# A change to a kernel

A Trainium2 kernel in raw Bass. Each change is traced through the code before it is run; then its result is given, and at the end why.

## The inputs

From the reference program:

~~~python
kernel_name = 'mk_gnn_ffn_d4_gnn_r8_5af5a5'
~~~

The reference program's inputs, by name, type and shape:

~~~text
x: float32 [1250, 512]
src: int32 [20000]
dst: int32 [20000]
edge_attr_4: float32 [20000, 4]
L0_gnn_W: float32 [512, 512]
L0_gnn_b: float32 [512]
L0_ffn_gate_w: float32 [8, 512]
L0_ffn_gate_b: float32 [8]
L0_ffn_w1: float32 [8, 512, 2048]
L0_ffn_b1: float32 [8, 2048]
L0_ffn_w2: float32 [8, 2048, 512]
L0_ffn_b2: float32 [8, 512]
L1_gnn_W: float32 [512, 512]
L1_gnn_W_edge: float32 [4, 512]
L1_gnn_att_src: float32 [4, 128]
L1_gnn_att_dst: float32 [4, 128]
L1_gnn_att_edge: float32 [4, 128]
L1_gnn_bias: float32 [512]
L1_gnn_gamma: float32 [512]
L1_gnn_beta: float32 [512]
L1_ffn_Wr: float32 [512, 8]
L1_ffn_br: float32 [8]
L1_ffn_W1: float32 [8, 512, 256]
L1_ffn_b1: float32 [8, 256]
L1_ffn_W2: float32 [8, 256, 512]
L1_ffn_b2: float32 [8, 512]
L2_gnn_W1: float32 [512, 1024]
L2_gnn_att_src1: float32 [4, 256]
L2_gnn_att_dst1: float32 [4, 256]
L2_gnn_b1: float32 [1024]
L2_gnn_W2: float32 [1024, 1024]
L2_gnn_att_src2: float32 [4, 256]
L2_gnn_att_dst2: float32 [4, 256]
L2_gnn_b2: float32 [1024]
L2_gnn_fcW: float32 [1024, 512]
L2_gnn_fcb: float32 [512]
L2_ffn_gfc1_w: float32 [512, 512]
L2_ffn_gfc1_b: float32 [512]
L2_ffn_gfc2_w: float32 [8, 512]
L2_ffn_gfc2_b: float32 [8]
L2_ffn_W1: float32 [256, 512]
L2_ffn_b1: float32 [256]
L2_ffn_W2: float32 [512, 256]
L2_ffn_b2: float32 [512]
L2_ffn_ln_g: float32 [512]
L2_ffn_ln_b: float32 [512]
L2_ffn_tv_W1: float32 [8, 256, 512]
L2_ffn_tv_b1: float32 [8, 256]
L2_ffn_tv_W2: float32 [8, 512, 256]
L2_ffn_tv_b2: float32 [8, 512]
L2_ffn_tv_ln_g: float32 [8, 512]
L2_ffn_tv_ln_b: float32 [8, 512]
L3_gnn_W_self: float32 [512, 512]
L3_gnn_W_neigh: float32 [512, 512]
L3_gnn_bias: float32 [512]
L3_gnn_gamma: float32 [512]
L3_gnn_beta: float32 [512]
L3_ffn_W_router: float32 [512, 32]
L3_ffn_b_router: float32 [32]
L3_ffn_W_up: float32 [8, 512, 1365]
L3_ffn_b_up: float32 [8, 1365]
L3_ffn_W_down: float32 [32, 1365, 512]
L3_ffn_b_down: float32 [32, 512]
~~~

## The kernel

This version passes the check below. Parts that the changes do not touch are left out, as marked.

~~~python
import math
from contextlib import ExitStack
import concourse.bass as bass
from concourse import mybir
F32 = mybir.dt.float32
BF16 = mybir.dt.bfloat16
F16 = mybir.dt.float16
I32 = mybir.dt.int32
U32 = mybir.dt.uint32
ALU = mybir.AluOpType
ACT = mybir.ActivationFunctionType
AX = mybir.AxisListType.X
ds = bass.ds
N, D, E = 1250, 512, 20000
TP, NT = 125, 10
KC = D // 128
EC = E // TP
BLK, CH = 512, 4
# ... lines 19 to 26 left out
    def up(self, k=1):
        self.count += k
        return self.sem, k
    def at(self, n):
        assert n > 0
        return self.sem, self.base + n
# ... lines 33 to 37 left out
    def keep(self, name, shape, dt=F32):
# ... lines 39 to 45 left out
    def sb(self, name, shape, dt=F32):
# ... lines 47 to 79 left out
class Norm:
# ... lines 81 to 155 left out
    def act_copy(self, k):
# ... lines 157 to 161 left out
        act.activation(self.tile(k), pt, ACT.Copy).then_inc(*self.copied.up())
# ... lines 163 to 182 left out
def prepare(g, edges, x, src, dst, edge_attr, W_edge, att_edge, W0, b0):
    nc = g.nc
    dve, pe, pool, sp, act = nc.vector, nc.tensor, nc.gpsimd, nc.sync, nc.scalar
# ... lines 186 to 199 left out
    g.PS = g.ctx.enter_context(nc.psum_tensor("psum", [128, 8, 512], F32))
    with Stage(g) as s:
# ... lines 202 to 239 left out
        evac, one, mm, kept = s.sig("rows_made"), s.sig("onehots"), s.sig("summed"), s.sig("added")
# ... lines 241 to 323 left out
        def pe_counts(j):
            u = j % 2
            pe.wait_ge(*target_hot.at(j + 1))
            for w, (a, b) in enumerate(SPANS):
                if j:
                    pe.wait_ge(*kept.at(3 * (j - 1) + w + 1))
# ... lines 330 to 452 left out
        def dve_counts():
# ... lines 454 to 458 left out
            dve.wait_ge(*kept.at(3 * NB))
# ... lines 460 to 522 left out
        def act_take(k):
            act.wait_ge(*norm.used.at(k + 1))
            act.activation(H[:, k, :], g.PS[0:TP, 2 + k % 2, :], ACT.Copy).then_inc(*evac.up())
        def act_totals(j):
            b = act.value_load(g.blk_tile[0:1, j:j + 1], min_val=0, max_val=NT - 1)
            for w, (x0, x1) in enumerate(SPANS):
                act.wait_ge(*mm.at(3 * j + w + 1))
                act.activation(row(C, b)[:, x0:x1], g.PS[0:TP, TOTAL + w, 0:x1 - x0], ACT.Copy).then_inc(*kept.up())
        def act_program():
            act.wait_ge(*src_in.at(32))
            act.activation(E8[:, :, 0], srci[:], ACT.Copy)
            act.activation(E8[:, :, 2:6], ea[:], ACT.Copy).then_inc(*attributes.up())
# ... lines 535 to 546 left out
            for i in range(NT):
                n = NT - 1 - i
                for k in range(3):
                    m = min(4, NT - 4 * k)
                    act.wait_ge(*turned.at(3 * i + k + 1))
                    act.activation(CT[0:TP, 4 * k:4 * k + m, n * TP:(n + 1) * TP],
                                   g.PS[0:TP, 3 * (i % 2) + k, 0:m * 128].rearrange("p (a b) -> p a b", b=128)[:, :, 0:TP],
                                   ACT.Copy).then_inc(*cc.up())
# ... lines 555 to 559 left out
class Router:
# ... lines 561 to 566 left out
        self.at = list(range(NT))
# ... lines 568 to 573 left out
        sp = self.g.nc.sync
# ... lines 575 to 600 left out
    def act_softmax(self):
        act = self.g.nc.scalar
        act.wait_ge(*self.shifted.at(1))
        act.activation(self.L[:], self.L[:], ACT.Exp).then_inc(*self.exped.up())
# ... lines 605 to 614 left out
    def slots(self, count, keep, WT=None, choice=None):
        s, ne = self.s, self.ne
        self.count, self.kept = count, keep
        self.at = [2 * (t % (NT // 2)) + t // (NT // 2) for t in range(NT)]
# ... lines 619 to 624 left out
    def pe_slots(self):
# ... lines 626 to 632 left out
        for k, (first, second) in enumerate(((self.val, self.rval), (self.idf, self.rid))):
            pe.transpose(g.PS[0:self.count, k, 0:ne], first[0:ne, :], g.ident[0:ne, 0:ne])
# ... lines 635 to 637 left out
    def dve_slots(self):
        dve, step, g, ne, v = self.g.nc.vector, Chain(self.g.nc.vector, self.v), self.g, self.ne, self.v
        WT, ix, val, idf, n = self.WT, self.ix, self.val, self.idf, self.kept
# ... lines 641 to 670 left out
class Search:
    SHIFTS = (26, 22, 18, 14, 10, 6, 2, 0)
    VALUES = 6
    def __init__(self, g, s, rt, count, keep, weights_room, places_room):
# ... lines 675 to 687 left out
        self.first = s.sb("not_first_tile", [TP, 2 * ne, NT])
# ... lines 689 to 709 left out
    def dve_constants(self):
        dve, g, ne, step = self.g.nc.vector, self.g, self.ne, Chain(self.g.nc.vector, self.v)
        dve.memset(self.first[:], 1.0).then_inc(*self.v.up())
        dve.tensor_scalar(self.tri[:], g.iota_tp[0:TP, :], g.pcol[0:TP, 0:1], None, ALU.is_gt).then_inc(*self.v.up())
        step(dve.tensor_copy(self.part[:, 0:1], g.pcol[:]))
        dve.memset(self.first[:, :, 0:1], 0.0).then_inc(*self.v.up())
# ... lines 716 to 767 left out
    def act_program(self):
        act, g = self.g.nc.scalar, self.g
        act.wait_ge(*self.ready.at(1))
        act.activation(self.wide[:, 0:5], self.rt.L[:, 0:5, :, None].to_broadcast([TP, 5, self.ne, 16]),
                       ACT.Copy).then_inc(*self.widened[0].up())
        act.wait_ge(*self.turned.at(1))
        act.activation(self.WT[:, 0:2, :], g.PS[:, 0:2, 0:2 * TP], ACT.Copy).then_inc(*self.part_in.up())
# ... lines 775 to 808 left out
    def dve_places(self):
# ... lines 810 to 824 left out
        step(dve.tensor_tensor_scan(self.cum[:].rearrange(flat), self.first[:].rearrange(flat),
# ... lines 826 to 881 left out
class FoldAttention:
    def __init__(self, g, s, layers):
# ... lines 884 to 889 left out
        WD = max(layer[0].shape[1] for layer in layers)
# ... lines 891 to 897 left out
        sp = self.g.nc.sync
# ... lines 899 to 902 left out
        sp, (layer, c, W, WA) = self.g.nc.sync, self.chunks[n]
# ... lines 904 to 919 left out
def ffn0(g, gate_w, gate_b, w1, b1, w2, b2, attention_weights):
    nc = g.nc
    dve, pe, act, sp, pool = nc.vector, nc.tensor, nc.scalar, nc.sync, nc.gpsimd
# ... lines 923 to 926 left out
    with Stage(g) as s:
# ... lines 928 to 940 left out
        biases, kept = s.sig("biases_loaded"), s.sig("x_to_y")
# ... lines 942 to 955 left out
        def sp_program():
# ... lines 957 to 962 left out
            dma_rows(sp, g.Y.rearrange("(t p) d -> p t d", p=TP), g.X, kept)
# ... lines 964 to 989 left out
        def pool_program():
# ... lines 991 to 996 left out
            pool.wait_ge(*kept.at(32))
# ... lines 998 to 1158 left out
def gnn1(g, W, bias, gamma, beta):
    NH, DH = 4, D // 4
# ... lines 1161 to 1172 left out
def gnn1_tables(g, s, ACC, AM, cst, constants_in, W, bias, gamma, beta, NH, DH):
    nc = g.nc
    dve, pe, act, sp = nc.vector, nc.tensor, nc.scalar, nc.sync
# ... lines 1176 to 1180 left out
    targets_stored, kept = s.sig("records_loaded"), s.sig("tile_added")
# ... lines 1182 to 1224 left out
    def act_program():
        act.wait_ge(*targets_turned.at(1))
        act.activation(drow[:], g.PS[0:HC, 7, 0:256].rearrange("c (h p) -> c h p", h=2),
                       ACT.Copy).then_inc(*targets_copied.up())
# ... lines 1229 to 1233 left out
        for t in range(NT):
# ... lines 1235 to 1238 left out
            if t >= 3:
                act.wait_ge(*stored[u].at(32 * (t // 3)))
                act.wait_ge(*kept.at(t - 2))
            act.activation(by_head(tb[u][:, 0:HW])[:, :, 0:DH], g.PS[0:TP, 2 + u, :].rearrange("p (h c) -> p h c", c=DH),
                           ACT.Copy).then_inc(*heads.up())
    def dve_program():
# ... lines 1245 to 1253 left out
        for t in range(NT):
# ... lines 1255 to 1265 left out
            dve.tensor_copy(ACC[:, t, :], tb[u][:, 0:HW]).then_inc(*kept.up())
# ... lines 1267 to 1279 left out
def gnn1_blocks(g, s, ACC, AM, NH, DH):
    nc = g.nc
    dve, pe, act, pool, sp = nc.vector, nc.tensor, nc.scalar, nc.gpsimd, nc.sync
# ... lines 1283 to 1292 left out
    al, ex = [s.sb(f"al{u}", [128, CH, NH]) for u in range(2)], [s.sb(f"ex{u}", [128, CH, NH]) for u in range(2)]
# ... lines 1294 to 1346 left out
    def dve_largest(j):
        dve.wait_ge(*spread.at(j + 1))
        dve.wait_ge(*onehot.at(3 * (j + 1)))
        for h in range(NH):
            dve.tensor_tensor_reduce(junk[:, h, :], mb[:], bank(h), 1.0, NEG, ALU.add, ALU.max,
                                     qm[:, h:h + 1]).then_inc(*top.up())
# ... lines 1353 to 1381 left out
    def dve_program():
# ... lines 1383 to 1387 left out
        for j in range(NB):
            tiles[j] = tile_of(dve, j)
            dve_largest(j)
# ... lines 1391 to 1450 left out
    def act_rows(j):
# ... lines 1452 to 1454 left out
        act.activation(qT[j % 2][:], g.PS[0:3 * N4, 4, 0:128], ACT.Copy).then_inc(*rowsT.up())
    def act_rescale(j):
# ... lines 1457 to 1461 left out
        act.activation(r[j % 3][:], rise[:], ACT.Exp, scale=-1.0).then_inc(*scale.up())
    def act_weights(j):
        act.wait_ge(*alpha.at(j + 1))
        act.activation(ex[j % 2][:], al[j % 2][:], ACT.Exp).then_inc(*expd.up())
        act.wait_ge(*expd.at(j + 1))
        for c in range(CH):
            heads = hg[j % RING][:, c, 0:HW].rearrange("p (h c) -> p h c", c=DH + 1)
            for h in range(NH):
                ins = act.activation(heads[:, h, :], heads[:, h, :], ACT.Copy, scale=ex[j % 2][:, c, h:h + 1])
# ... lines 1471 to 1536 left out
def ffn1(g, Wr, br, W1, b1, W2, b2):
    nc = g.nc
    dve, pe, act, sp, pool = nc.vector, nc.tensor, nc.scalar, nc.sync, nc.gpsimd
# ... lines 1540 to 1542 left out
    with Stage(g) as s:
        XT, XN = s.sb("XT", [128, KC, N]), s.sb("XN", [TP, NT, D])
# ... lines 1545 to 1548 left out
        before, cum = s.sb("before", [TP, NE, NT]), s.sb("cum", [TP, NE, NT])
# ... lines 1550 to 1565 left out
        up, up_in, ht, relu = s.sig("up_done"), s.sig("bias_added"), s.sig("turned"), s.sig("activated")
# ... lines 1567 to 1666 left out
        def act_program():
            rt.norm.act_program()
            act.wait_ge(*shifted.at(1))
            act.activation(top[:], top[:], ACT.Exp).then_inc(*exped.up())
            for j in range(SB + 2):
                if j < SB:
# ... lines 1673 to 1675 left out
                    act.activation(xT[j % 2][:].rearrange("p c n -> p (c n)"), g.PS[:, j % 2, :],
                                   ACT.Copy).then_inc(*xt_in.up())
# ... lines 1678 to 1713 left out
            for e in range(NE - 1):
                step(dve.scalar_tensor_tensor(blkb[:], blkf[:], cblk[0:1, e:e + 1], blkb[:], ALU.is_ge, ALU.add))
            step(dve.tensor_copy(blk[:], blkb[:]))
            dve.nop().then_inc(*experts.up())
            dve.wait_ge(*exped.at(1))
            step(dve.reciprocal(gate[:], top[:]))
            step(dve.tensor_tensor(gate[:], gate[:], top[:], ALU.mult))
        def dve_up(j):
            u = j % 2
            e = dve.value_load(blk[0:1, j:j + 1], min_val=0, max_val=NE - 1)
            dve.wait_ge(*up.at(j + 1))
            if j >= 2:
                dve.wait_ge(*ht.at(j - 1))
            dve.tensor_tensor(h[u][:], g.PS[:, 2 + u, 0:F], row(b1b, e), ALU.add).then_inc(*up_in.up())
        def dve_down(j):
            u = j % 2
            e = dve.value_load(blk[0:1, j:j + 1], min_val=0, max_val=NE - 1)
            dve.wait_ge(*down.at(j + 1))
            if j >= 2:
                dve.wait_ge(*stored[u].at(16 * (j // 2)))
            dve.tensor_tensor(y[u][:], g.PS[:, 6 + u, :], row(b2b, e), ALU.add).then_inc(*down_in.up())
        def dve_program():
            rt.dve_logits()
            dve_places()
            dve.wait_ge(*biases.at(32))
            for j in range(SB + 2):
                if 1 <= j <= SB:
                    dve_up(j - 1)
                if j >= 2:
                    dve_down(j - 2)
            for t in range(NT):
                dve.wait_ge(*gathered[t % YR].at(16 * (t // YR + 1)))
                dve.scalar_tensor_tensor(g.X[:, t, :], yt[t % YR][:], gate[:, t:t + 1], g.X[:, t, :],
                                         ALU.mult, ALU.add).then_inc(*added.up())
                dve.wait_ge(*added.at(t + 1))
                tile_statistics(g, t)
        sp_program()
        pool_program()
        pe_program()
        act_program()
        dve_program()
def gnn2(g, W1, b1, W2, b2, fcW, fcb):
    nc = g.nc
    dve, pe, act, sp, pool = nc.vector, nc.tensor, nc.scalar, nc.sync, nc.gpsimd
    NH, WD = 4, W1.shape[1]
    C8, DH, HK = WD // 128, WD // 4, 4 * NT
    PS = g.PS
    flat = PS[:].rearrange("p b n -> p (b n)")
    where = [0, 5 * 512 - N]
    cuts = [((0, 512), (512, 1024), (1024, N)), ((N - 1024, N - 512), (N - 512, N), (0, N - 1024))]
    pieces = ((0, 512), (512, 1024), (1024, N))
    with Stage(g) as s:
        HH, XO = s.sb("HH", [TP, NT, WD]), s.sb("XO", [128, C8, N])
        MKF = s.sb("MK", [128, 5, N])
        MK = MKF[:].rearrange("p a n -> p (a n)").bitcast(BF16).rearrange("p (t n) -> p t n", t=NT)
        ct, psum, RD = [MKF[:, u, :] for u in range(3)], MKF[0:TP, 3, :], MKF[:, 4, :]
        z = [g.X[:].rearrange("p t d -> p (t d)")[:, u * N:(u + 1) * N] for u in range(4)]
        RR = [s.sb(f"rows{u}", [128, N]) for u in range(4)]
        Wt = s.sb("W", [128, C8, WD])
        fcT = Wt[:, 0:4, :].rearrange("p a n -> p (a n)").rearrange("p (c n) -> p c n", n=D)
        fb, bc, br = s.sb("fcb", [TP, D]), s.sb("biases", [128, 2 * C8]), s.sb("bias_rows", [2 * C8, 128])
        R8, RT, RDs = s.sb("R8", [8, N]), s.sb("RT", [2 * NT, TP]), s.sb("RDs", [NT, TP])
        ASD, AS2 = s.sb("ASD", [TP, NT, 8]), s.sb("AS2", [TP, NT, NH])
        MX, AB = s.sb("MX", [TP, NH, NT]), s.sb("AB", [TP, NH, 2, NT])
        junk, den = s.sb("junk", [TP, N], BF16), s.sb("den", [TP, NT])
        v, w_in, b_in = s.sig("dve_steps"), s.sig("weights_loaded"), s.sig("biases_loaded")
        f_in = s.sig("router_loaded")
        bT, bc_in = s.sig("b1_turned"), s.sig("b1_copied")
        mask_in, kept, x_in = s.sig("mask_loaded"), s.sig("x_to_y"), s.sig("y_to_x")
        as_rows, as_copied, as_stored = s.sig("as_rows"), s.sig("as_rows_copied"), s.sig("as_rows_stored")
        as_spread = [s.sig(f"as_row_spread{h}") for h in range(NH)]
        cols, cols_in = s.sig("as_columns"), s.sig("as_columns_copied")
        head_max, ab = s.sig("head_max"), s.sig("ab_ready")
        abT, ab_copied, ab_stored = s.sig("ab_turned"), s.sig("ab_copied"), s.sig("ab_stored")
        ab_in = [s.sig(f"ab_spread{u}") for u in range(2)]
        linear, hh = s.sig("linear_done"), s.sig("hh_copied")
        ct_in = [s.sig(f"counts_loaded{u}") for u in range(3)]
        lin, mx, ex, pm = s.sig("lin"), s.sig("mx"), s.sig("ex"), s.sig("pm")
        mm, half, raw, sm = s.sig("mm"), s.sig("half_done"), s.sig("raw_copied"), s.sig("summed")
        dens, rden, rdT, rd_copied = s.sig("dens"), s.sig("rden"), s.sig("rden_turned"), s.sig("rden_copied")
# ... lines 1794 to 1800 stand in the diff
            h, k = divmod(n, NT)
            return h * (NT - 1) + max(k, 1)
        def sp_mask(l):
            sp.dma_start(MK, g.MASK.rearrange("(t p) n -> p t n", p=128)).then_inc(*mask_in.up(16))
        def sp_counts(n):
            if n >= 3:
                sp.wait_ge(*pm.at(n - 2))
            k = n % NT
            sp.dma_start(ct[n % 3], g.CT[k * 128:(k + 1) * 128, :]).then_inc(*ct_in[n % 3].up(16))
        def sp_program():
            for l, b in enumerate((b1, b2)):
                sp.dma_start(br[l * C8:(l + 1) * C8, :], b.rearrange("(c p) -> c p", p=128)).then_inc(*b_in.up(16))
            sp_mask(0)
            sp.dma_start(Wt[:, 0:KC, :], rows_of(W1)).then_inc(*w_in.up(16))
            sp.dma_start(fb[:], bcast(fcb, TP)).then_inc(*f_in.up(16))
# ... lines 1816 to 1823 stand in the diff
                        if l == 0:
                            sp.dma_start(Wt[:], rows_of(W2)).then_inc(*w_in.up(16))
                        else:
                            sp.dma_start(fcT, rows_of(fcW)).then_inc(*w_in.up(16))
                if l == 0:
                    sp.wait_ge(*pm.at(HK))
                    sp.wait_ge(*scaled.at(2 * NH))
                    sp_mask(1)
            sp.wait_ge(*mm.at(2 * HK))
            sp.wait_ge(*sm.at(adds(2 * HK - 1)))
            dma_rows(sp, g.X, g.Y.rearrange("(t p) d -> p t d", p=TP), x_in)
        def pool_spread_head(l, h):
            n = l * NH + h
            if h < 2:
                pool.wait_ge(*head_max.at(l * HK + (2 * h + 2) * NT))
            else:
                pool.wait_ge(*mx.at((n - 1) * NT))
                pool.wait_ge(*lin.at((n - 1) * NT))
            for j in range(2):
                row = 8 + 2 * h + j
                pool.dma_start(RR[2 * (h % 2) + j][:], bcast(g.ROWS[row, :], 128)).then_inc(*ab_in[h % 2].up(16))
        def pool_weights(l, h):
            n = l * NH + h
            pool.wait_ge(*rd_copied.at(n + 1))
            pool.dma_start(g.ROWS[16 + h, :].rearrange("(t n) -> t n", n=TP), RDs[:]).then_inc(*rd_stored.up(16))
            pool.wait_ge(*rd_stored.at(16 * (n + 1)))
            if h:
                pool.wait_ge(*scaled.at(2 * n))
            pool.dma_start(RD, bcast(g.ROWS[16 + h, :], 128)).then_inc(*rd_in.up(16))
        def pool_program():
            for l in range(2):
                pool.wait_ge(*as_copied.at(l + 1))
                pool.dma_start(g.ROWS[0:8, :], R8[:]).then_inc(*as_stored.up(16))
                pool.wait_ge(*as_stored.at(16 * (l + 1)))
                if l:
                    pool.wait_ge(*mx.at(HK))
                    pool.wait_ge(*lin.at(HK))
                for h in range(NH):
                    pool.dma_start(RR[h][:], bcast(g.ROWS[h, :], 128)).then_inc(*as_spread[h].up(16))
                for h in range(NH):
                    n = l * NH + h
                    pool.wait_ge(*ab_copied.at(n + 1))
                    pool.dma_start(g.ROWS[8 + 2 * h:10 + 2 * h, :].rearrange("j (t n) -> (j t) n", n=TP),
                                   RT[:]).then_inc(*ab_stored.up(16))
                    pool.wait_ge(*ab_stored.at(16 * (n + 1)))
                    if h == 1:
                        pool_spread_head(l, 0)
                pool_spread_head(l, 1)
                pool_weights(l, 0)
                pool_spread_head(l, 2)
                pool_weights(l, 1)
                pool_spread_head(l, 3)
                pool_weights(l, 2)
                pool_weights(l, 3)
        def pe_rows(l):
            if l == 0:
                pe.wait_ge(*norm.copied.at(NT))
            else:
                pe.wait_ge(*rd_copied.at(NH))
                pe.wait_ge(*relu.at(2 * NH - 2))
            for c in range(kc(l)):
                if l and c == C8 - 2:
                    pe.wait_ge(*relu.at(2 * NH))
                for w, (x0, x1) in enumerate(pieces):
                    ins = pe.matmul(PS[0:8, 5 + w, 0:x1 - x0], (g.WA1, g.WA2)[l][:, c, :], XO[:, c, x0:x1],
                                    start=(c == 0), stop=(c == kc(l) - 1))
            ins.then_inc(*as_rows.up())
        def pe_columns(l):
            pe.wait_ge(*as_copied.at(l + 1))
            for t in range(NT):
                ins = pe.transpose(PS[0:TP, 1, 8 * t:8 * t + 8], R8[:, t * TP:(t + 1) * TP], g.ident[0:8, 0:8])
            ins.then_inc(*cols.up())
        def pe_ab(l, h):
            n = l * NH + h
# ... lines 1898 to 1904 stand in the diff
            if l:
                pe.wait_ge(*raw.at(2 * NH))
            for t in range(NT):
                for w in range(2):
                    i = 2 * t + w
                    if i >= 3:
                        pe.wait_ge(*hh.at(2 * NT * l + i - 2))
                    for c in range(kc(l)):
                        ins = pe.matmul(PS[0:TP, 2 + i % 3, :], XO[:, c, t * TP:(t + 1) * TP],
                                        Wt[:, c, w * 512:(w + 1) * 512], start=(c == 0), stop=(c == kc(l) - 1))
                    ins.then_inc(*linear.up())
                for h in ab_after[l].get(t, ()):
                    pe_ab(l, h)
        def pe_piece(n, c, i):
            h, k = divmod(n % HK, NT)
            x0, x1 = cuts[c][i]
            at = where[c] + x0
            return pe.matmul(flat[:, at:at + x1 - x0], HH[:, k, h * DH + c * 128:h * DH + c * 128 + 128],
                             z[n % 4][:, x0:x1], start=(k == 0 and i < 2), stop=(k == NT - 1 or i == 2),
                             skip_group_check=True)
        def pe_dens(i):
            pe.wait_ge(*sm.at((NT - 1) * (i + 1)))
            for t in range(NT):
                ins = pe.matmul(PS[0:TP, 5, t:t + 1], psum[:, t * TP:(t + 1) * TP], g.ones[0:TP, 0:1],
                                start=True, stop=True)
            ins.then_inc(*dens.up())
        def pe_rden(i):
            pe.wait_ge(*rden.at(i + 1))
            if i:
                pe.wait_ge(*rd_copied.at(i))
# ... lines 1935 to 1941 stand in the diff
                    pe_dens(i - 1)
                for k in range(NT):
                    n = l * HK + h * NT + k
                    pe.wait_ge(*pm.at(n + 1))
                    if k == 0:
                        for c in range(2):
                            if i:
                                pe.wait_ge(*raw.at(2 * i - 1 + c))
                            pe_piece(n, c, 0)
                            pe_piece(n, c, 1)
                        pe.matmul(PS[:, 2, :], g.zeros[0:1, 0:128], g.zeros[0:1, :], start=True, stop=True)
                        pe_piece(n, 0, 2)
                        pe_piece(n, 1, 2).then_inc(*mm.up())
                    else:
                        pe_piece(n, 0, 0)
                        pe_piece(n, 0, 1)
                        pe_piece(n, 0, 2)
                        ins = pe_piece(n, 1, 2)
                        if k == NT - 1:
                            ins.then_inc(*half.up())
                        pe_piece(n, 1, 0)
# ... lines 1963 to 1968 stand in the diff
            pe.wait_ge(*w_in.at(48))
            pe.wait_ge(*raw.at(4 * NH))
            for t0 in range(0, NT, 4):
                tiles = range(t0, min(t0 + 4, NT))
                for c0, c1 in ((0, C8 - 2), (C8 - 2, C8)):
                    pe.wait_ge(*relu.at(4 * NH - 2 if c0 == 0 else 4 * NH))
                    for t in tiles:
                        if t >= 4 and c0 == 0:
                            pe.wait_ge(*fc_in.at(t - 3))
                        for c in range(c0, c1):
                            ins = pe.matmul(PS[0:TP, t % 4, :], XO[:, c, t * TP:(t + 1) * TP], fcT[:, c, :],
                                            start=(c == 0), stop=(c == C8 - 1))
                        if c1 == C8:
                            ins.then_inc(*fc.up())
        def pe_program():
            for k in range(NT):
                norm.pe_turn(k)
            pe.wait_ge(*b_in.at(32))
            pe.transpose(PS[:, 2, 0:2 * C8], br[:], g.ident[0:2 * C8, 0:2 * C8]).then_inc(*bT.up())
            pe.wait_ge(*bc_in.at(1))
            for l in range(2):
                pe_rows(l)
                if l:
                    pe.wait_ge(*raw.at(2 * NH))
                pe_columns(l)
                pe_linear(l)
                pe_attention(l)
            pe_fc()
        def act_ab(l, h):
            n = l * NH + h
# ... lines 1999 to 2005 stand in the diff
                    i = 2 * t + w
                    act.wait_ge(*linear.at(2 * NT * l + i + 1))
# ... lines 2008 to 2013 stand in the diff
                act.wait_ge(*ab_in[h % 2].at(64 * l + 32 * (h // 2 + 1)))
            if n >= 4:
                act.wait_ge(*mm.at(n - 3))
                act.wait_ge(*sm.at(adds(n - 4)))
            act.activation(z[n % 4], RR[2 * (h % 2) + 1][0:TP, :], ACT.Identity,
                           bias=AS2[:, k, h:h + 1]).then_inc(*lin.up())
        def act_raw(i):
            h = i % NH
            for c in range(2):
                act.wait_ge(*(half.at(i + 1) if c == 0 else mm.at(NT * (i + 1))))
                act.activation(XO[:, 2 * h + c, :], flat[:, where[c]:where[c] + N], ACT.Copy).then_inc(*raw.up())
        def act_rden(i):
            act.wait_ge(*rdT.at(i + 1))
            if i:
                act.wait_ge(*rd_stored.at(16 * i))
            act.activation(RDs[:], PS[0:NT, 6, 0:TP], ACT.Copy).then_inc(*rd_copied.up())
        def act_relu(i):
            l, h = divmod(i, NH)
            for c in range(2):
                act.wait_ge(*scaled.at(2 * i + c + 1))
# ... lines 2034 to 2051 stand in the diff
                    act_rden(l * NH + h - 1)
                if h and k == 8:
                    act_relu(l * NH + h - 1)
            act_raw(l * NH + NH - 1)
            act_rden(l * NH + NH - 1)
            act_relu(l * NH + NH - 1)
        def act_program():
            norm.act_program()
            for l in range(2):
                act.wait_ge(*as_rows.at(l + 1))
                if l:
                    act.wait_ge(*as_stored.at(16))
                act.activation(R8[:], flat[0:8, 5 * 512:5 * 512 + N], ACT.Copy).then_inc(*as_copied.up())
                act_linear(l)
                act_attention(l)
        def dve_max(l):
            step = Chain(dve, v)
            dve.wait_ge(*cols.at(l + 1))
            step(dve.tensor_copy(ASD[:].rearrange("p t j -> p (t j)"), PS[0:TP, 1, 0:8 * NT]))
# ... lines 2071 to 2076 stand in the diff
                        dve.wait_ge(*head_max.now())
# ... lines 2078 to 2083 stand in the diff
                step(dve.tensor_tensor(AB[:, h, 0, :], ad, MX[:, h, :], ALU.subtract))
                step(dve.scalar_tensor_tensor(AB[:, h, 1, :], ad, 0.2, MX[:, h, :], ALU.mult, ALU.subtract))
                dve.nop().then_inc(*ab.up())
        def dve_largest(n):
            l, (h, k) = n // HK, divmod(n % HK, NT)
            dve.wait_ge(*lin.at(n + 1))
            dve.scalar_tensor_tensor(z[n % 4], RR[2 * (h % 2)][0:TP, :], ASD[:, k, h:h + 1], z[n % 4],
                                     ALU.add, ALU.max).then_inc(*mx.up())
        def dve_weights(n):
            l, (h, k) = n // HK, divmod(n % HK, NT)
            dve.wait_ge(*ex.at(n + 1))
            dve.wait_ge(*ct_in[n % 3].at(16 * (n // 3 + 1)))
            dve.scalar_tensor_tensor(z[n % 4], z[n % 4], 1.0, ct[n % 3][0:TP, :], ALU.min, ALU.mult).then_inc(*pm.up())
            if k == 0:
                return
            dve.wait_ge(*pm.at(n + 1))
            if k == 1:
                if l * NH + h:
                    dve.wait_ge(*dens.at(l * NH + h))
                dve.scalar_tensor_tensor(psum, z[(n - 1) % 4], 1e-16 / TP, z[n % 4], ALU.add, ALU.add).then_inc(*sm.up())
            else:
                dve.wait_ge(*sm.now())
                dve.tensor_tensor(psum, psum, z[n % 4], ALU.add).then_inc(*sm.up())
        def dve_rden(i):
            dve.wait_ge(*dens.at(i + 1))
            if i:
                dve.wait_ge(*rdT.at(i))
            dve.reciprocal(den[:], PS[0:TP, 5, 0:NT]).then_inc(*rden.up())
        def dve_scale(i):
            h = i % NH
            dve.wait_ge(*rd_in.at(16 * (i + 1)))
# ... lines 2115 to 2131 stand in the diff
                    dve_scale(l * NH + h - 1)
            dve_rden(l * NH + NH - 1)
            dve_scale(l * NH + NH - 1)
        def dve_program():
            norm.dve_statistics()
            for k in range(NT):
                norm.dve_load(k)
            dve.wait_ge(*bT.at(1))
            dve.tensor_copy(bc[:], PS[:, 2, 0:2 * C8]).then_inc(*bc_in.up())
            for l in range(2):
                dve_max(l)
                dve_attention(l)
            dve.wait_ge(*f_in.at(16))
            dve.wait_ge(*x_in.at(32))
            dve.tensor_tensor(g.X[:], g.X[:], fb[:, None, :].to_broadcast([TP, NT, D]), ALU.add).then_inc(*fb_in.up())
            dve.wait_ge(*fb_in.at(1))
            for t in range(NT):
                dve.wait_ge(*fc.at(t + 1))
                dve.tensor_tensor(g.X[:, t, :], g.X[:, t, :], PS[0:TP, t % 4, :], ALU.add).then_inc(*fc_in.up())
                dve.wait_ge(*fc_in.at(t + 1))
                tile_statistics(g, t)
        sp_program()
        pool_program()
        pe_program()
        act_program()
        dve_program()
def ffn2(g, ahead, gfc1, gfc1_b, gfc2, gfc2_b, W1, b1, W2, b2, ln_g, ln_b, tW1, tb1, tW2, tb2, tg, tb):
    nc = g.nc
    dve, pe, act, sp, pool = nc.vector, nc.tensor, nc.scalar, nc.sync, nc.gpsimd
    NE, F = tb1.shape
    FC = F // 128
    GP, UP = 3 * KC, 3 * FC
    full = [TP, NT, D]
    with Stage(g) as s:
        XT, XN = s.sb("XT", [128, KC, N]), s.sb("XN", [TP + 1, NT, D])
        plus = s.sb("ident_and_ones", [TP + 1, TP])
        G1, G2 = s.sb("G1", [128, KC, D]), s.sb("G2", [128, KC, NE])
        g1b, g2b = s.sb("g1b", [128, KC]), s.sb("g2b", [NE, 1])
        w1, w2 = s.sb("w1", [128, KC, F]), s.sb("w2", [128, FC, D])
        t1, t2 = s.sb("t1", [128, NE, KC * F]), s.sb("t2", [128, NE, FC * D])
        b1c, tb1r, tb2r = s.sb("b1c", [128, FC]), s.sb("tb1r", [NE, F]), s.sb("tb2r", [NE, D])
        b2m, lng, lnb = s.sb("b2m", [1, D]), s.sb("lng", [TP, D]), s.sb("lnb", [TP, D])
        st, mv = s.sb("st", [TP, NT, 6]), s.sb("mv", [TP, NT, 2])
        rs = s.sb("rs", [TP, NT])
        tl, l8 = s.sb("tl", [NE, 2, D]), s.sb("l8", [NE, 2, D])
        gsum, gh, gsr = s.sb("gsum", [128, KC, 3]), s.sb("gh", [128, 2, 512]), s.sb("gsr", [128, KC])
        gc, gd, gb = s.sb("gc", [NE, 1]), s.sb("gd", [NE, NE]), s.sb("gb", [128, NE])
        hT = s.sb("hT", [128, FC, N])
        gate_in, vectors, loaded = s.sig("router_loaded"), s.sig("biases_loaded"), s.sig("weights_loaded")
        v, p = s.sig("dve_steps"), s.sig("pool_steps")
        gate_up, gate_relu, gate_sum = s.sig("gate_up"), s.sig("gate_relu"), s.sig("gate_summed")
        gate_dot, gate_ready, gate_out = s.sig("gate_dot"), s.sig("gate_ready"), s.sig("gate_spread")
        merged, w1_in, w2_in = s.sig("biases_merged"), s.sig("w1_merged"), s.sig("w2_merged")
        up, relu = s.sig("up_done"), s.sig("activated")
        down, normed = s.sig("down_done"), s.sig("rows_weighted")
        summed, spread, lnb_in, b2_in = s.sig("counts_summed"), s.sig("logits_out"), s.sig("beta_added"), s.sig("x_loaded")
        ready_lnb = s.sig("weights_ready")
        var, root, ready = s.sig("radicand"), s.sig("root"), s.sig("scaled")
        norm = Norm(g, s, XT=XT, XN=XN)
        def sp_program():
            def load(dst, src, sig):
                sp.dma_start(dst, src).then_inc(*sig.up(16))
            load(G1[:], rows_of(gfc1), gate_in)
            load(g1b[:], gfc1_b, gate_in)
            load(lng[:], bcast(ln_g, TP), vectors)
            load(lnb[:], bcast(ln_b, TP), vectors)
            load(tl[:, 0, :], tg, vectors)
            load(tl[:, 1, :], tb, vectors)
            load(l8[:, 0, :], bcast(ln_g, NE), vectors)
            load(l8[:, 1, :], bcast(ln_b, NE), vectors)
            load(G2[:], rows_of(gfc2), loaded)
            load(g2b[:], gfc2_b.rearrange("(e a) -> e a", a=1), loaded)
            load(w1[:], rows_of(W1), loaded)
            load(w2[:], rows_of(W2), loaded)
            load(b1c[:], b1, loaded)
            load(tb1r[:], tb1, loaded)
            load(tb2r[:], tb2, loaded)
            load(b2m[:], b2.rearrange("(a n) -> a n", a=1), loaded)
            for e in range(NE):
                load(t1[:, e, :].rearrange("p (c n) -> p c n", n=F), rows_of(tW1[e]), loaded)
# ... lines 2212 to 2359 left out
def last_layers(g, out, rooms, ahead, gW, Wr, br, Wu, bu, Wd, bd):
    nc = g.nc
    dve, pe, act, sp, pool = nc.vector, nc.tensor, nc.scalar, nc.sync, nc.gpsimd
# ... lines 2363 to 2376 left out
    with Stage(g) as s:
        XN_all = s.sb("XN", [128, NT, D])
        XN = XN_all[0:TP]
# ... lines 2380 to 2386 left out
        S = view(flat[3], TP, 0, NT, D)
# ... lines 2388 to 2396 left out
        done, kept = s.sig("tiles_done"), s.sig("x_to_out")
        ct_in = [s.sig(f"counts_loaded{n}") for n in range(len(LOADS))]
        summed, taken = s.sig("ct_rows_used"), s.sig("tile_added")
        first = Norm(g, s, xn=[XN[:, u, :] for u in range(2)], xT=xT[0])
# ... lines 2401 to 2440 left out
        def sp_program():
# ... lines 2442 to 2451 left out
            sp.wait_ge(*first.used.at(NT))
            sp_down(0, 0, FM, lw[ring(0)])
            for i, (t0, t1) in enumerate(GROUPS):
# ... lines 2455 to 2458 left out
                dma_rows(sp, out_rows[:, t0:t1, :], g.X[:, t0:t1, :], kept)
# ... lines 2460 to 2481 left out
        def pe_linear(k, u, xT):
# ... lines 2483 to 2490 left out
            ins.then_inc(*first.used.up())
# ... lines 2492 to 2519 left out
        def dve_take(k, u):
            dve.wait_ge(*first.used.at(k + 1))
# ... lines 2522 to 2527 left out
        def dve_tile(t):
            step = Chain(dve, first.v)
# ... lines 2530 to 2559 left out
        def pool_program():
            pool.wait_ge(*vectors.at(48))
            pool.wait_ge(*first.normed.at(NT))
# ... lines 2563 to 2569 left out
            pool.wait_ge(*kept.now())
# ... lines 2571 to 2623 left out
        def pe_program():
            first.pe_program(pe_linear)
# ... lines 2626 to 2645 left out
        def act_program():
            first.act_program()
# ... lines 2648 to 2666 left out
        def dve_program():
            step = Chain(dve, first.v)
# ... lines 2669 to 2671 left out
            first.dve_statistics()
            first.dve_load(0)
            first.dve_load(1)
            dve.wait_ge(*vectors.at(48))
            for k in range(NT):
                if k + 2 < NT:
                    first.dve_load(k + 2)
# ... lines 2679 to 2695 left out
            dve.wait_ge(*kept.now())
# ... lines 2697 to 2726 left out
        def dram(name, shape, dt=F32):
# ... lines 2728 to 2801 left out
~~~

## The check

Each version is built for the chip and then run in the instruction-level simulator with its race detector on. The run must end, and the outputs must be finite and agree with the reference within bounds. A version can fail by a data race, a semaphore race, a deadlock, NaN or inf, wrong values, a read of memory that it has not written, or a refusal by the build. The simulator fills memory that was never written with NaN and refuses most reads of bytes that still belong to an earlier tile.

## Change 1, to the kernel above

~~~diff
--- before.py
+++ after.py
@@ -1794,7 +1794,7 @@
         rd_stored, rd_in, scaled, relu = s.sig("rden_stored"), s.sig("rden_spread"), s.sig("scaled"), s.sig("activated")
         fc, fc_in, fb_in = s.sig("fc_done"), s.sig("tile_added"), s.sig("bias_added")
         norm = Norm(g, s, XT=XO)
-        ab_after = [{3: (0,), 5: (1,), 7: (2,), 9: (3,)}, {2: (0,), 3: (1,), 4: (2,), 5: (3,)}]
+        ab_after = [{3: (0,), 5: (1,), 7: (2,)}, {2: (0,), 3: (1,), 4: (2,), 5: (3,)}]
         def kc(l):
             return KC if l == 0 else C8
         def adds(n):
@@ -1816,8 +1816,9 @@
             sp.wait_ge(*norm.normed.at(NT))
             dma_rows(sp, g.Y.rearrange("(t p) d -> p t d", p=TP), g.X, kept)
             for l in range(2):
-                sp.wait_ge(*head_max.at(HK * (l + 1)))
                 for k in range(HK):
+                    if k < 3:
+                        sp.wait_ge(*head_max.at(l * HK + (NH - 1) * NT + 2 * (k + 1)))
                     sp_counts(l * HK + k)
                     if k == 2:
                         sp.wait_ge(*linear.at(2 * NT * (l + 1)))
@@ -1898,7 +1899,7 @@
             pe.wait_ge(*ab.at(n + 1))
             if h:
                 pe.wait_ge(*ab_copied.at(n))
-            pe.transpose(PS[0:2 * NT, 0, 0:TP], AB[:, h, :, :].rearrange("p j t -> p (j t)"),
+            pe.transpose(PS[0:2 * NT, 7, 0:TP], AB[:, h, :, :].rearrange("p j t -> p (j t)"),
                          g.ident[0:TP, 0:TP]).then_inc(*abT.up())
         def pe_linear(l):
             pe.wait_ge(*w_in.at(16 * (l + 1)))
@@ -1935,7 +1936,6 @@
             pe.transpose(PS[0:NT, 6, 0:TP], den[:], g.ident[0:TP, 0:TP]).then_inc(*rdT.up())
         def pe_attention(l):
             pe.wait_ge(*hh.at(2 * NT * (l + 1)))
-            pe.wait_ge(*ab_copied.at(NH * (l + 1)))
             for h in range(NH):
                 i = l * NH + h
                 if h:
@@ -1963,6 +1963,8 @@
                         pe_piece(n, 1, 1).then_inc(*mm.up())
                     if h and k == 0:
                         pe_rden(i - 1)
+                    if l == 0 and h == 0 and k == 1:
+                        pe_ab(l, NH - 1)
             pe_dens(l * NH + NH - 1)
             pe_rden(l * NH + NH - 1)
         def pe_fc():
@@ -1999,7 +2001,7 @@
             act.wait_ge(*abT.at(n + 1))
             if n:
                 act.wait_ge(*ab_stored.at(16 * n))
-            act.activation(RT[:], PS[0:2 * NT, 0, 0:TP], ACT.Copy).then_inc(*ab_copied.up())
+            act.activation(RT[:], PS[0:2 * NT, 7, 0:TP], ACT.Copy).then_inc(*ab_copied.up())
         def act_linear(l):
             for t in range(NT):
                 for w in range(2):
@@ -2008,6 +2010,17 @@
                     act.activation(HH[:, t, w * 512:(w + 1) * 512], PS[0:TP, 2 + i % 3, :], ACT.Copy).then_inc(*hh.up())
                 for h in ab_after[l].get(t, ()):
                     act_ab(l, h)
+                if t == 6:
+                    if l == 0:
+                        act.wait_ge(*kept.at(32))
+                        act.wait_ge(*bc_in.at(1))
+                    act_lin(l * HK)
+                    act_lin(l * HK + 1)
+                if t == 8:
+                    act_exp(l * HK)
+        def act_exp(n):
+            act.wait_ge(*mx.at(n + 1))
+            act.activation(z[n % 4], z[n % 4], ACT.Exp).then_inc(*ex.up())
         def act_lin(n):
             l, (h, k) = n // HK, divmod(n % HK, NT)
             if k == 0:
@@ -2034,18 +2047,15 @@
                 act.activation(XO[:, 2 * h + c, :], XO[:, 2 * h + c, :], ACT.Relu,
                                bias=bc[:, 2 * i + c:2 * i + c + 1]).then_inc(*relu.up())
         def act_attention(l):
-            if l == 0:
-                act.wait_ge(*kept.at(32))
-                act.wait_ge(*bc_in.at(1))
             first, end = l * HK, (l + 1) * HK
-            act_lin(first)
-            act_lin(first + 1)
             for n in range(first, end):
                 h, k = divmod(n - first, NT)
-                act.wait_ge(*mx.at(n + 1))
-                act.activation(z[n % 4], z[n % 4], ACT.Exp).then_inc(*ex.up())
+                if n > first:
+                    act_exp(n)
                 if n + 2 < end:
                     act_lin(n + 2)
+                if l == 0 and n == first + 2:
+                    act_ab(l, NH - 1)
                 if h and k == 0:
                     act_raw(l * NH + h - 1)
                 if h and k == 2:
@@ -2071,6 +2081,8 @@
             step(dve.tensor_scalar(AS2[:], ASD[:, :, 0:NH], 0.2, None, ALU.mult))
             dve.wait_ge(*mask_in.at(16 * (l + 1)))
             for h in range(NH):
+                if l == 0 and h == NH - 1:
+                    dve_first_largest(l)
                 dve.wait_ge(*as_spread[h].at(16 * (l + 1)))
                 for t in range(NT):
                     if head_max.count > head_max.base:
@@ -2078,6 +2090,8 @@
                     dve.tensor_tensor_reduce(junk[:], MK[0:TP, t, :], RR[h][0:TP, :], 1.0, NEG, ALU.add, ALU.max,
                                              MX[:, h, t:t + 1]).then_inc(*head_max.up())
                 dve.wait_ge(*head_max.now())
+                if l == 0 and h == NH - 1:
+                    dve_weights(l * HK)
                 ad = ASD[:, :, 4 + h]
                 step(dve.tensor_tensor(MX[:, h, :], MX[:, h, :], ad, ALU.add))
                 step(dve.scalar_tensor_tensor(MX[:, h, :], MX[:, h, :], 0.2, MX[:, h, :], ALU.mult, ALU.max))
@@ -2115,17 +2129,22 @@
             for c in range(2):
                 dve.wait_ge(*raw.at(2 * i + c + 1))
                 dve.tensor_tensor(XO[:, 2 * h + c, :], XO[:, 2 * h + c, :], RD, ALU.mult).then_inc(*scaled.up())
+        def dve_first_largest(l):
+            dve.wait_ge(*ab_in[0].at(64 * l + 32))
+            dve_largest(l * HK)
         def dve_attention(l):
             first, end = l * HK, (l + 1) * HK
-            dve.wait_ge(*ab_in[0].at(64 * l + 32))
-            dve_largest(first)
+            if l:
+                dve_first_largest(l)
+                dve_weights(first)
             for n in range(first, end):
                 h, k = divmod(n - first, NT)
                 if n + 1 < end:
                     if k == NT - 1 and h < NH - 1:
                         dve.wait_ge(*ab_in[(h + 1) % 2].at(64 * l + 32 * ((h + 1) // 2 + 1)))
                     dve_largest(n + 1)
-                dve_weights(n)
+                if n > first:
+                    dve_weights(n)
                 if h and k == 0:
                     dve_rden(l * NH + h - 1)
                 if h and k == 6:
~~~

### Trace

1. Hunks in order.
- `ab_after[0]` loses `9: (3,)`: head 3 of layer 0 leaves the linear loop.
- `sp_program`: one wait for all of `head_max` becomes a wait per count load for k < 3. Touches `ct[0..2]`, which alias the mask `MK`.
- `pe_ab` and `act_ab`: PSUM bank 0 becomes bank 7.
- `pe_attention`: the `ab_copied` wait is removed; `pe_ab(0, 3)` is added after piece k = 1.
- `act_linear`: at t = 6 `act_lin` of the layer's first two tiles, at t = 8 `act_exp` of the first. Touches `z`, `lin`, `ex`.
- `act_attention`: those calls leave; `act_ab(0, 3)` is added at n = 2.
- `dve_max`, layer 0: `dve_first_largest` before head 3, `dve_weights(0)` after its maxima.
- `dve_attention`: the first largest and weights stay there only for layer 1.

2. Does bank 7 collide? `pe_rows` writes `PS[0:8, 5 + w, ...]`, banks 5 to 7, and ACT copies them into `R8` with `as_copied`. `pe_columns` waits for `as_copied.at(l + 1)` before any `pe_ab` of the layer. The attention pieces span flat columns 0 to 1249 and 1310 to 2559, banks 0 to 4; `dens` uses bank 5 and `rden` bank 6. Between heads `pe.wait_ge(*ab_copied.at(n))` orders the ACT read before the next transpose. `pe_rows(1)` waits for `rd_copied.at(NH)`, which ACT signals long after `act_ab(0, 3)`. Bank 7 is clear.

3. What did the removed `ab_copied` wait protect? It kept attention off bank 0 while ACT read it; that read is now in bank 7. Bank 1 still holds the columns that DVE copies to `ASD`, but the first piece waits for `pm.at(n + 1)`, and DVE issues that after its `Chain` steps on `ASD`. Banks 2 to 4 are guarded by `hh.at(2 * NT * (l + 1))`. The removal closes.

4. Can layer 0 deadlock?
- ACT has passed `act_ab` for heads 0 and 1 by t = 5. At t = 6 it waits for `ab_in[0].at(32)`.
- Pool issues that spread after `ab_stored` 32 and `head_max.at(20)`, both reachable.
- `act_lin(0)` and `act_lin(1)` give `lin` 1 and 2. DVE, after head 2 and its `ab`, runs `dve_largest(0)` with `lin.at(1)`, giving `mx` 1.
- ACT at t = 7 takes `abT` 3, which needs `ab` 3, already made. At t = 8 `act_exp(0)` gives `ex` 1.
- DVE finishes head 3 and runs `dve_weights(0)`, needing `ct_in[0].at(16)`. SP sends that at `head_max` 32, already reached.
- PE needs `hh` 20, then `pm` 1 and 2. After k = 1 it does `pe_ab(0, 3)` with `ab` 4.
- ACT at n = 2, after `act_exp(2)`, runs `act_lin(4)`, needing `mm` 1 and `sm` 1, then `act_ab(0, 3)`. `mm` 1 was issued before the transpose, and `sm` 1 follows `dve_weights(1)`.
- Pool then stores head 3 and spreads head 1, which ACT needs at n = 8.
No cycle appears.

5. Is the moved `z` write safe? `z` aliases `g.X`, and layer 0 still waits for `kept.at(32)` before `act_lin`. In layer 1, `act_lin(40)` waits for `mm.at(37)` and `sm.at(adds(36))`, which release `z[0]`; `act_lin(41)` waits for `mm.at(38)` likewise. `RR[0]` and `RR[1]` are overwritten only at `head_max` 20 within the layer, after heads 0 and 1. Both `z` and `RR` hold.

6. Do the count loads overwrite mask tiles still being read? `ct` is `[MKF[:, u, :] for u in range(3)]`, 1250 fp32 or 5000 bytes per slot. `MK` is the same bytes as bf16, 2500 bytes per tile. So `ct[0]` covers tiles 0 and 1, `ct[1]` tiles 2 and 3, `ct[2]` tiles 4 and 5.
Layer 0: k = 0, 1, 2 wait for `head_max` 32, 34, 36. Head 3 reads tile t as count 30 + t + 1, so 32 releases tiles 0 and 1, 34 releases 2 and 3, 36 releases 4 and 5. With n = k the slots are 0, 1, 2. Layer 0 is exact.

7. Layer 1: n = l * HK + k = 40 + k, and `sp_counts` writes `ct[n % 3]`.
- k = 0: n = 40, 40 % 3 = 1, so the write goes to `ct[1]`, bytes 5000 to 9999, tiles 2 and 3. The wait is `head_max.at(40 + 30 + 2)` = 72, only tiles 0 and 1 of head 3 being done. Tiles 2 and 3 are read by the reduces that reach 73 and 74.
- k = 1: n = 41, slot 2, tiles 4 and 5. The wait is 74; the reads end at 76.
- k = 2: n = 42, slot 0. The wait is 76; tiles 0 and 1 are long done.
The slot has rotated because 40 is not a multiple of 3, and the wait goes by k.

8. Does another wait order them? Inside `sp_counts(40)` the only one is `pm.at(38)`, met in layer 0. Before it SP waited for `pm.at(HK)` and `scaled.at(2 * NH)` and issued `sp_mask(1)`; all of that precedes layer 1's maxima. DVE between 72 and 73 waits only on its own `head_max` and then issues `tensor_tensor_reduce(junk[:], MK[0:TP, 2, :], ...)`. `ct_in[1]` is waited on only afterwards, in `dve_weights(40)`. The DMA write into `MKF[:, 1, :]` and DVE's reads of tiles 2 and 3 therefore have no order. The Trainium skill's overview says engines run in parallel and synchronise only through semaphores, and none stands here. The old single wait, `head_max.at(80)`, covered every slot; its replacement does not.

9. Could something fail sooner? In layer 1 all four `pe_ab` come by t = 5, so `act_lin(40)` at t = 6 has its spread, and DVE's `mx` 41 meets `act_exp(40)` at t = 8. No hang precedes the race. The new operands keep shapes and engines already legal for them: a transpose and an ACT copy in bank 7. Lines not printed do not lie between the SP wait and its DMA.

10. Weighing: the unordered write over mask tiles 2 to 5 in layer 1 exists on every schedule, since no semaphore covers it. Wrong head-3 maxima or garbage read as bf16 might follow from it, but the race detector should meet the unordered accesses first. Forecast: a data race between the layer 1 count load and the head 3 mask read.

Verdict before the run: it fails with a data race (chance of passing: 4 in 100).

### Result

The version failed with a data race.

~~~text
RaceCondition: Single-core race (core 0)
WRITE(MK_8) without proper synchronization with prior op READ(MK_8) which is DVE instruction #3216, but this WRITE is only synchronized with DVE instructions through #3215. The current op is SDMA packets on HWDGE queue of SP (qSPDynamicHW) engines 0,1,2,3,4,5,6,7,8,9,10,11,12,13,14,15 (#331 on engine 0).
Prior Instruction I-23233 : DVE TENSOR_TENSOR_REDUCE_ADD_MAX wait:S[head_max]>=72 out=[dt.bfloat16@junk_8_set:[[1250, 125], [1, 1250]], dt.float32@MX_8_set+32:[[40, 125], [1, 1]]] in=[dt.bfloat16@MK_8_set+2500:[[12500, 125], [1, 1250]], dt.float32@rows3_8_set:[[1250, 125], [1, 1250]], -1000000000000000000000000000000, 1] isa_opcode=174 verify=True op_name=TENSOR_TENSOR_REDUCE_ADD_MAX rd1_en=True subdim=0 shape=CustomDveShape.TTSS imm2=0.0 row=2 perf_max=0 stateful=False 
Current Instruction I-20597 :  SP DMACopy wait:S[pm]>=38 out=[dt.float32@MK_8_set+1250:[[6250, 128], [1, 1250]]] in=[dt.float32@CT_set:[[1250, 128], [1, 1250]]] queue=qSPDynamicHW mode=Copy oob_is_err=True cce_op=AluOpType.bypass single_packet=False ant_dge_precooked=True  update:S[counts_loaded1]+=16
~~~

## Trying a fix

Step 7 found it: the write at `MK_8_set+1250` (fp32), behind `pm` 38, is load 40 into `ct[1]`; DVE #3216 reads tile 2 at +2500 (bf16). The wait before `sp_counts` must count by slot, `(l * HK + k) % 3`, which mends load 41 too.

~~~diff
--- before.py
+++ after.py
@@ -1819,5 +1819,5 @@
                 for k in range(HK):
                     if k < 3:
-                        sp.wait_ge(*head_max.at(l * HK + (NH - 1) * NT + 2 * (k + 1)))
+                        sp.wait_ge(*head_max.at(l * HK + (NH - 1) * NT + 2 * ((l * HK + k) % 3 + 1)))
                     sp_counts(l * HK + k)
                     if k == 2:
~~~

Layer 0 keeps 32, 34, 36. Layer 1 waits for 74, 76, 72 before slots 1, 2, 0, so both mask tiles under each slot have been read; the last wait is already met by 76. All counts are reached inside `dve_max(1)`, before `dve_weights(40)` needs `ct_in[1]`, so no cycle arises. The remaining risk is a second fault in the moved `act_lin` and `act_exp` calls or in bank 7 that the race hid; the printed waits cover them. Chance of passing: 91 in 100.

The patched version passed the check.

The pass bears out the slot arithmetic for loads 40 and 41. The patch cures the fault without extra order; it takes back no hunk and keeps the separate waits, and the printed code shows no other place to mend. "must count by slot" is too strong: any `head_max` wait reaching 74 for load 40 and 76 for load 41 would do. The other hunks passed only together, and the patched version was not run on a chip.

## Why change 1 failed

The rule comes from `sp_counts`, which writes load n to `ct[n % 3]`, and from the aliasing of `ct` and `MK`: a load may overwrite a slot only after the last reduce over the two mask tiles beneath it. Before the change, one `head_max` wait for the whole layer stood ahead of all its loads, so the rotation of the slots did not matter.

On a chip. It is exposed as well: the overview page of the Trainium skill says engines run in parallel and synchronise only through semaphores, so counts could replace mask values before DVE reads them. Not run.

The trace in hindsight. Step 7 decided it, and step 8 held in finding no other wait that orders the two. Step 5 is false in "`RR[0]` and `RR[1]` are overwritten only at `head_max` 20 within the layer": `as_spread` fills them at the layer's start, and the head 2 spread writes them again after `mx` and `lin` reach 10 in layer 0 and 50 in layer 1. The outcome does not rest on it. The second pair of step 7, load 41, is not in the message but has the same arithmetic; the patched version removes it. The pass of that version, which keeps the bank 7 and reordering edits, supports the conclusions of steps 2 to 5 and 9 in the simulator only.

To carry over. When one broad wait before loads into a rotating buffer is split into one wait per load, make each wait reach the last read of the bytes under the slot actually written. Counting by `n % 3` does this here, and a later wait would also be safe. Recount wherever n does not start at a multiple of the ring size, as in the second layer.
